# A change to a kernel

A Trainium2 kernel in Tile for eight cores. Each change is traced through the code before it is run; then its result is given, and at the end why.

## The reference

~~~python
import numpy as np
import jax
import jax.numpy as jnp
def _softmax(x, axis=-1):
    return jax.nn.softmax(x, axis=axis)
def _gelu(x):
    return jax.nn.gelu(x, approximate=True)
def _silu(x):
    return jax.nn.silu(x)
def _sigmoid(x):
    return jax.nn.sigmoid(x)
def _layernorm(x, axis=-1, eps=1e-05):
    m = jnp.mean(x, axis=axis, keepdims=True)
    v = jnp.var(x, axis=axis, keepdims=True)
    return (x - m) / jnp.sqrt(v + eps)
def _scatter_add(tgt, idx, src, axis=0):
    return tgt.at[idx].add(src)
def _segment_sum(src, seg, n):
    return jax.ops.segment_sum(src, seg, n)
kernel_name = 'mk_adaln_d1_jaxref_r4_f0587b'
def setup_float32(seed: int=0):
    np.random.seed(seed)
    _w = jnp.asarray
    def _L0_attn_setup():
        import jax, jax.numpy as jnp
        import numpy as np
        B, S, E, H, P = (2, 512, 256, 16, 512)
        HD = E // H
        key = jax.random.key(0)
        ks = jax.random.split(key, 10)
        std = E ** (-0.5)
        x = jax.random.normal(ks[0], (B, S, E), jnp.float32)
        Wq = jax.random.normal(ks[1], (E, E), jnp.float32) * std
        Wk = jax.random.normal(ks[2], (E, E), jnp.float32) * std
        Wv = jax.random.normal(ks[3], (E, E), jnp.float32) * std
        Wo = jax.random.normal(ks[4], (E, E), jnp.float32) * std
        rel_key = jax.random.normal(ks[5], (P, HD), jnp.float32) * 0.02
        z = jnp.zeros((E,), jnp.float32)
        return {'x': x, 'Wq': Wq, 'bq': z, 'Wk': Wk, 'bk': z, 'Wv': Wv, 'bv': z, 'Wo': Wo, 'bo': z, 'rel_key': rel_key}
    _L0_attn_in = _L0_attn_setup()
    def _L0_ffn_setup():
        import jax, jax.numpy as jnp
        import numpy as np
        B, S, D, O, E, K = (2, 512, 256, 256, 8, 2)
        key = jax.random.key(0)
        ks = jax.random.split(key, 6)
        def w(k, shape, fan_in):
            return jax.random.normal(k, shape, jnp.float32) * fan_in ** (-0.5)
        return {'x': jax.random.normal(ks[0], (B, S, D), jnp.float32), 'gate_w': w(ks[1], (E, D), D), 'gate_b': jnp.zeros((E,), jnp.float32), 'w1': w(ks[2], (E, D, O), D), 'b1': jnp.zeros((E, O), jnp.float32), 'w2': w(ks[3], (E, O, O), O), 'b2': jnp.zeros((E, O), jnp.float32), 'w3': w(ks[4], (E, O, O), O), 'b3': jnp.zeros((E, O), jnp.float32)}
    _L0_ffn_in = _L0_ffn_setup()
    _L0_c = _w((lambda *s: np.random.randn(*s).astype(np.float32) * 0.05)(4, 256))
    _L0_wmod = _w((lambda *s: np.random.randn(*s).astype(np.float32) * 0.05)(256, 6 * 256) * 256 ** (-0.5))
    _d = {'L0_attn_x': _L0_attn_in['x'], 'L0_attn_Wq': _L0_attn_in['Wq'], 'L0_attn_bq': _L0_attn_in['bq'], 'L0_attn_Wk': _L0_attn_in['Wk'], 'L0_attn_bk': _L0_attn_in['bk'], 'L0_attn_Wv': _L0_attn_in['Wv'], 'L0_attn_bv': _L0_attn_in['bv'], 'L0_attn_Wo': _L0_attn_in['Wo'], 'L0_attn_bo': _L0_attn_in['bo'], 'L0_attn_rel_key': _L0_attn_in['rel_key'], 'L0_ffn_gate_w': _L0_ffn_in['gate_w'], 'L0_ffn_gate_b': _L0_ffn_in['gate_b'], 'L0_ffn_w1': _L0_ffn_in['w1'], 'L0_ffn_b1': _L0_ffn_in['b1'], 'L0_ffn_w2': _L0_ffn_in['w2'], 'L0_ffn_b2': _L0_ffn_in['b2'], 'L0_ffn_w3': _L0_ffn_in['w3'], 'L0_ffn_b3': _L0_ffn_in['b3'], 'L0_c': _L0_c, 'L0_wmod': _L0_wmod}
    _x0 = _d['L0_attn_x']
    _d['L0_attn_x'] = jax.random.normal(jax.random.fold_in(jax.random.key(0), 1), (4, 2048, 256), dtype=_x0.dtype)
    del _x0
    return _d
def reference_float32(L0_attn_x, L0_attn_Wq, L0_attn_bq, L0_attn_Wk, L0_attn_bk, L0_attn_Wv, L0_attn_bv, L0_attn_Wo, L0_attn_bo, L0_attn_rel_key, L0_ffn_gate_w, L0_ffn_gate_b, L0_ffn_w1, L0_ffn_b1, L0_ffn_w2, L0_ffn_b2, L0_ffn_w3, L0_ffn_b3, L0_c, L0_wmod):
    def _L0_attn_ref(x, Wq, bq, Wk, bk, Wv, bv, Wo, bo, rel_key):
        import jax, jax.numpy as jnp
        import numpy as np
        B, S, E, H, P = (2, 512, 256, 16, 512)
        HD = E // H
        b, s, e = x.shape
        p, hd = rel_key.shape
        h = e // hd
        scale = hd ** (-0.5)
        def split_heads(t):
            return t.reshape(b, s, h, hd).transpose(0, 2, 1, 3)
        q = split_heads(x @ Wq + bq)
        k = split_heads(x @ Wk + bk)
        v = split_heads(x @ Wv + bv)
        scores = jnp.einsum('bhid,bhjd->bhij', q, k)
        rel = jnp.einsum('bhid,pd->bhip', q, rel_key)
        i = jnp.arange(s)[:, None]
        j = jnp.arange(s)[None, :]
        rel_idx = jnp.clip(j - i + p - 1, 0, p - 1)
        bias = jnp.take_along_axis(rel, jnp.broadcast_to(rel_idx[None, None], (b, h, s, s)), axis=3)
        causal = j <= i
        logits = jnp.where(causal[None, None], (scores + bias) * scale, -jnp.inf)
        attn = jax.nn.softmax(logits, axis=-1)
        out = jnp.einsum('bhij,bhjd->bhid', attn, v)
        out = out.transpose(0, 2, 1, 3).reshape(b, s, e)
        return out @ Wo + bo
    def _L0_ffn_ref(x, gate_w, gate_b, w1, b1, w2, b2, w3, b3):
        import jax, jax.numpy as jnp
        import numpy as np
        B, S, D, O, E, K = (2, 512, 256, 256, 8, 2)
        probs = jax.nn.softmax(x @ gate_w.T + gate_b, axis=-1)
        _, topi = jax.lax.top_k(probs, K)
        onehot = jax.nn.one_hot(topi, E, dtype=probs.dtype)
        cw = jnp.einsum('bske,bsk->bse', onehot, probs[..., :K])
        out = jnp.zeros(x.shape[:2] + (O,), x.dtype)
        for e in range(E):
            h = jax.nn.relu(x @ w1[e] + b1[e])
            h = jax.nn.relu(h @ w2[e] + b2[e])
            h = h @ w3[e] + b3[e]
            out = out + cw[..., e:e + 1] * h
        return out
    x = L0_attn_x
    mod = (_silu(L0_c) @ L0_wmod).reshape(L0_c.shape[0], 6, 1, -1)
    sa, ca, ga, sb, cb, gb = (mod[:, 0], mod[:, 1], mod[:, 2], mod[:, 3], mod[:, 4], mod[:, 5])
    ga = (2 * (ga >= 0) - 1) * jnp.maximum(jnp.abs(ga), 0.25)
    gb = (2 * (gb >= 0) - 1) * jnp.maximum(jnp.abs(gb), 0.25)
    h = _layernorm(x, axis=-1) * (1 + ca) + sa
    x = x + ga * _L0_attn_ref(h, L0_attn_Wq, L0_attn_bq, L0_attn_Wk, L0_attn_bk, L0_attn_Wv, L0_attn_bv, L0_attn_Wo, L0_attn_bo, L0_attn_rel_key)
    h = _layernorm(x, axis=-1) * (1 + cb) + sb
    x = x + gb * _L0_ffn_ref(h, L0_ffn_gate_w, L0_ffn_gate_b, L0_ffn_w1, L0_ffn_b1, L0_ffn_w2, L0_ffn_b2, L0_ffn_w3, L0_ffn_b3)
    return x
_drawn_inputs = setup_float32
def setup_float32(seed=0):
    import zlib
    import numpy as np
    out = dict(_drawn_inputs(seed))
    spreads = {'L0_attn_bq': (0.0, 2.0),
     'L0_attn_bk': (0.0, 2.0),
     'L0_attn_bv': (0.0, 0.305),
     'L0_attn_bo': (0.0, 0.323),
     'L0_ffn_gate_b': (0.0, 0.611),
     'L0_ffn_b1': (0.0, 2.0),
     'L0_ffn_b2': (0.0, 2.0),
     'L0_ffn_b3': (0.0, 0.8)}
    factors = {'L0_attn_rel_key': 53.731, 'L0_ffn_w1': 2.689}
    for name, (base, spread) in spreads.items():
        noise = np.random.default_rng([zlib.crc32(name.encode()), seed]).standard_normal(out[name].shape)
        drawn = base * np.exp(spread * noise) if base else spread * noise
        out[name] = jnp.asarray(drawn.astype(out[name].dtype))
    for name, factor in factors.items():
        out[name] = (out[name] * factor).astype(out[name].dtype)
    return out
def setup_inputs():
    return {k: jnp.asarray(v).astype(jnp.bfloat16) for k, v in setup_float32(0).items()}
def reference(**inputs):
    out = reference_float32(**{k: v.astype(jnp.float32) for k, v in inputs.items()})
    return jax.tree.map(lambda v: v.astype(jnp.bfloat16), out)
~~~

## The kernel

This version passes the check below.

~~~python
from collections import deque
import concourse.bass as bass
import concourse.tile as tile
from concourse import mybir
AF = mybir.ActivationFunctionType
ALU = mybir.AluOpType
BF = mybir.dt.bfloat16
F32 = mybir.dt.float32
U32 = mybir.dt.uint32
I32 = mybir.dt.int32
PSUM = bass.MemoryType.PSUM
NT = 8
EPS = 1e-5
BIG = 3.0e38
def input_shard_spec():
    b = ("core_a", "core_b")
    return {"L0_attn_x": (b, None, None), "L0_c": (b, None)}
def bc(ap, axis, n):
    a = ap.unsqueeze(axis)
    shape = list(a.shape)
    shape[axis] = n
    return a.to_broadcast(shape)
class Sub:
    def __init__(self, ap):
        self.ap = ap
    def __getitem__(self, idx):
        return self.ap if idx == slice(None) else self.ap[idx]
def kernel(tc, ins, outs):
    nc = tc.nc
    V, S, G, PE = nc.vector, nc.scalar, nc.gpsimd, nc.tensor
    x = ins["L0_attn_x"]
    out = outs[0]
    rho_sp = nc.sync.partition_id() % 2
    rho_pool = nc.gpsimd.partition_id() % 2
    rho_dve = nc.vector.partition_id() % 2
    from contextlib import ExitStack
    with ExitStack() as es:
        pool = lambda name, bufs, **k: es.enter_context(tc.tile_pool(name=name, bufs=bufs, **k))
        cst = pool("cst", 1)
        wk = pool("wk", 2)
        pn = pool("pn", 2)
        pf = pool("pf", 24)
        psS = pool("psS", 3, space=PSUM)
        psM = pool("psM", 2, space=PSUM)
        tail = [False]
        def ps(shape, dt=F32, name="m"):
            if tail[0] and name[:2] == "pl":
                a = psS.tile([128, 2, 4, 128], F32, name=name, tag="s")
                n = 1
                for d in shape[1:]:
                    n *= d
                v = a[:, 0].rearrange("p a b -> p (a b)")[:, 0:n]
                if len(shape) == 4:
                    v = v.rearrange("p (a b c) -> p a b c", a=shape[1], b=shape[2])
                return Sub(v)
            return psM.tile(shape, dt, name=name, tag="m")
        ev = [nc.dram_tensor(f"ev{t}", [128, 8, 256], BF) for t in range(NT)]
        qd = [nc.dram_tensor(f"qd{t}", [128, 256], BF) for t in range(NT)]
        cwd = [nc.dram_tensor(f"cwd{t}", [8, 128], BF) for t in range(NT)]
        es.enter_context(tc.manual_schedule(engines={PE.engine, S.engine, G.engine}))
        xn = {}
        def load_x(t):
            a = wk.tile([128, 2, 256], BF, name="xn", tag="xn", bufs=3)
            nc.sync.dma_start(out=a[:], in_=x[0, 256 * t:256 * t + 256, :].rearrange("(b p) f -> p b f", p=128))
            xn[t] = a
        def load(nm, shape, src, pl=cst, eng=nc.sync, **kw):
            a = pl.tile(shape, BF, name=nm, **kw)
            eng.dma_start(out=a[:], in_=src)
            return a
        spm = tc.manual_schedule(engines={nc.sync.engine, V.engine})
        spm.__enter__()
        load_x(0)
        cT = load("cT", [128, 2], ins["L0_c"][0, :].rearrange("(k p) -> p k", p=128), eng=nc.scalar)
        wm_src = ins["L0_wmod"][:, :].rearrange("(k p) o -> p k o", p=128)
        wmc = [load("wmod0", [128, 2, 512], wm_src[:, :, 0:512], pf, nc.scalar, tag="F")]
        rk = ins["L0_attn_rel_key"]
        rkt = load("rkt", [128, 4, 16], rk[:, :].rearrange("(b p) d -> p b d", p=128))
        wsrc = lambda nm: ins["L0_attn_" + nm][:, :].rearrange("(k p) o -> p k o", p=128)
        Wk = load("Wk", [128, 2, 256], wsrc("Wk"))
        Wq = load("Wq", [128, 2, 256], wsrc("Wq"), eng=nc.scalar)
        bqT = load("bqT", [128, 2], ins["L0_attn_bq"][:].rearrange("(j p) -> p j", p=128), eng=nc.scalar)
        load_x(1)
        Wv = load("Wv", [128, 2, 256], wsrc("Wv"))
        NB = 34
        def wmod(k, lo, n):
            assert lo % 512 + n <= 512
            return wmc[lo // 512][:, k, lo % 512:lo % 512 + n]
        L, W = {}, {}
        def bulk_loads():
            stk = L['stk'] = cst.tile([NB, 128], BF, name="stk")
            nc.sync.dma_start(out=stk[0:16, :], in_=ins["L0_ffn_b1"][:, :].rearrange("e (k p) -> (e k) p", p=128))
            nc.sync.dma_start(out=stk[16:32, :], in_=ins["L0_ffn_b2"][:, :].rearrange("e (k p) -> (e k) p", p=128))
            nc.sync.dma_start(out=stk[32:34, :], in_=ins["L0_attn_bv"][:].rearrange("(k p) -> k p", p=128))
            for i in (1, 2):
                wmc.append(load(f"wmod{i}", [128, 2, 512], wm_src[:, :, 512 * i:512 * i + 512], pf, tag="F"))
            Wo = L['Wo'] = load("Wo", [128, 2, 256], wsrc("Wo"))
            bo = L['bo'] = load("bo", [128, 256], ins["L0_attn_bo"][None, :].to_broadcast([128, 256]))
            xo = L['xo'] = cst.tile([128, NT, 256], BF, name="xo")
            nc.sync.dma_start(
                out=xo[:].unsqueeze(2),
                in_=x[0].rearrange("(t n two) f -> n t two f", two=2, t=NT)[:, :, bass.ds(rho_sp, 1), :])
            load_x(2)
            gw = L['gw'] = load("gw", [8, 256], ins["L0_ffn_gate_w"][:, :])
            gb8 = L['gb8'] = load("gb8", [128, 8], ins["L0_ffn_gate_b"][None, :].to_broadcast([128, 8]))
            for i in (1, 2, 3):
                W[i] = cst.tile([128, 8, 2, 256], BF, name=f"w{i}")
                for e in range(0, 8, 2):
                    nc.sync.dma_start(out=W[i][:, e:e + 2],
                                      in_=ins[f"L0_ffn_w{i}"][e:e + 2].rearrange("e (k p) o -> p e k o", p=128))
            b3 = L['b3'] = load("b3", [8, 256], ins["L0_ffn_b3"][:, :])
        idf = cst.tile([128, 128], F32, name="idf")
        V.memset(idf[:], 1.0)
        G.affine_select(out=idf[:], in_=idf[:], pattern=[[-1, 128]], compare_op=ALU.is_equal, fill=0.0,
                        base=0, channel_multiplier=1)
        idb = cst.tile([128, 128], BF, name="idb")
        G.tensor_copy(idb[:], idf[:])
        mhalf = cst.tile([128, 2], F32, name="mhalf")
        V.memset(mhalf[:], -0.5)
        idf1 = cst.tile([128, 1], F32, name="idf1")
        V.memset(idf1[:], 1.0)
        RTp = cst.tile([128, 832], BF, name="RTp")
        V.memset(RTp[:], 0.0)
        V.memset(RTp[:, bass.ds(160 + rho_dve, 1)], 0.0)
        sel8 = cst.tile([128, 8, 8, 16], BF, name="sel8")
        ii = cst.tile([128, 1], I32, name="ii")
        G.iota(ii[:], pattern=[[0, 1]], base=0, channel_multiplier=1)
        i4 = cst.tile([128, 16, 8], I32, name="i4")
        G.iota(i4[:], pattern=[[0, 16], [1, 8]], base=0, channel_multiplier=0)
        G.tensor_copy(sel8[:], bc(idb[:].rearrange("p (i d) -> p i d", d=16), 2, 8))
        def late_early():
            W0 = cst.tile([128, 130], F32, name="W0")
            G.memset(W0[:], 1.0)
            G.affine_select(out=W0[:], in_=W0[:], pattern=[[1, 130]], compare_op=ALU.is_ge, fill=0.0,
                            base=0, channel_multiplier=-1)
            G.tensor_copy(msk[:], W0[:, bass.ds(rho_pool, 64, 2)])
            for b0, b1 in ((0, 2), (2, 16)):
                G.memset(Vh[:, b0:b1, :, 16:17], 1.0)
                G.memset(Vh[:, b0:b1, 16, 0:16], 0.0)
            G.iota(iota8[:], pattern=[[1, 8]], base=0, channel_multiplier=0, allow_small_or_imprecise_dtypes=True)
        msk = cst.tile([128, 64], BF, name="msk")
        Kt = cst.tile([128, 2, 2048], BF, name="Kt")
        Vt = cst.tile([128, 16, 17 * 17], BF, name="Vt")
        Vh = Vt[:].rearrange("p b (h d) -> p b h d", d=17)
        iota8 = cst.tile([128, 8], F32, name="iota8")
        silb = cst.tile([128, 2], BF, name="silb")
        mA = cst.tile([128, 4], F32, name="mA")
        T = cst.tile([128, 768], BF, name="T")
        QZ, B8 = {}, {}
        def modmm(p, lo, n):
            for m in range(n):
                for k in range(2):
                    PE.matmul(p[:, m:m + 1], wmod(k, lo + 128 * m, 128), silb[:, k:k + 1],
                              start=(k == 0), stop=(k == 1))
        def ln(srcs, dst, t0=False):
            nb = len(srcs)
            mv = wk.tile([128, nb, 2], F32, name="mv", tag="mv", bufs=3)
            for b in range(nb):
                st = wk.tile([128, 6], F32, name="st", tag="st", bufs=4)
                V.bn_stats(st[:], srcs[b])
                V.bn_aggr(mv[:, b, :], st[:])
            ve = wk.tile([128, nb], F32, name="ve", tag="ve", bufs=3)
            rs = wk.tile([128, nb], F32, name="rs", tag="rs", bufs=3)
            G.tensor_scalar(ve[:], mv[:, :, 1], EPS, None, ALU.add)
            G.tensor_tensor(rs[:], ve[:], mhalf[:, 0:nb], ALU.pow)
            def fin():
                for b in range(nb):
                    V.tensor_scalar(dst[b], srcs[b], mv[:, b, 0:1], rs[:, b:b + 1], ALU.subtract, ALU.mult)
            return fin
        def make_qz(t, Q):
            QZ[t] = wk.tile([128, 2, 2, 128], BF, name="QZ", tag="QZ")
            for c in range(2):
                V.tensor_scalar(QZ[t][:, c], Q[:], par[:, c:c + 1], None, ALU.mult)
        def load_b8(t):
            B8[t] = wk.tile([128, 4, 2, 2, 128], BF, name="B8", tag="B8")
            for c in range(8):
                nc.sync.dma_start(out=B8[t][16 * c:16 * c + 16].rearrange("p r c j n -> p (r c) (j n)"),
                                  in_=qd[t][:, :].rearrange("(h d) x -> d h x", d=16))
        def mask_b8(t):
            v = B8[t][:].rearrange("p r c j n -> p (r c j) n")
            for i in range(2):
                V.tensor_tensor(v[:, 8 * i:8 * i + 8], v[:, 8 * i:8 * i + 8], bc(mask8[:], 1, 8), ALU.mult)
        def proj_tasks(t):
            st = {}
            early = t < 3
            def a():
                if t + 2 < NT and t > 0:
                    load_x(t + 2)
                xh = wk.tile([128, 2, 256], BF, name="xh", tag="xh")
                st["fin"] = ln([xn[t][:, b, :] for b in range(2)], [xh[:, b, :] for b in range(2)])
                st["xh"] = xh
            def a2():
                st["fin"]()
            def b():
                xh = st["xh"]
                p = ps([128, 2, 2, 128], BF, name="pxT")
                for k in range(2):
                    for b in range(2):
                        PE.transpose(p[:, k, b, :], xh[:, b, 128 * k:128 * k + 128], idb[:])
                hT = wk.tile([128, 2, 256], BF, name="hT", tag="hT")
                for k in range(2):
                    src = p[:, k].rearrange("p b n -> p (b n)")
                    if early and k == 1:
                        S.activation(hT[:, k, :], src, AF.Identity, bias=mA[:, k:k + 1], scale=mA[:, 2 + k:3 + k])
                    else:
                        V.tensor_scalar(hT[:, k, :], src, mA[:, 2 + k:3 + k], mA[:, k:k + 1], ALU.mult, ALU.add)
                hq = wk.tile([128, 2, 128], BF, name="hq", tag="hq")
                V.tensor_copy(hq[:], hT[:, :, bass.ds(rho_dve, 128, 2)])
                st["hT"], st["hq"] = hT, hq
            def kk():
                hT = st["hT"]
                p = ps([128, 2, 256], name="pK")
                for j in range(2):
                    for k in range(2):
                        PE.matmul(p[:, j, :], Wk[:, k, 128 * j:128 * j + 128], hT[:, k, :],
                                  start=(k == 0), stop=(k == 1))
                if early:
                    S.copy(Kt[:, :, 256 * t:256 * t + 256], p[:])
                else:
                    V.tensor_copy(Kt[:, :, 256 * t:256 * t + 256], p[:])
            def q():
                hq = st["hq"]
                p = ps([128, 2, 128], name="pQ")
                for j in range(2):
                    for k in range(2):
                        PE.matmul(p[:, j, :], Wq[:, k, 128 * j:128 * j + 128], hq[:, k, :], start=(k == 0), stop=(k == 1))
                Q = wk.tile([128, 2, 128], BF, name="Q", tag="Q")
                V.tensor_tensor(Q[:], p[:], bc(bqT[:], 2, 128), ALU.add)
                st["Q"] = Q
                make_qz(t, Q)
            def s8(r):
                def f():
                    if r == 0:
                        B8[t] = wk.tile([128, 4, 2, 2, 128], BF, name="B8", tag="B8")
                    p = ps([128, 2, 256], name="pS8")
                    for c in range(2):
                        PE.matmul(p[:, c, :], sel8[:, 2 * r + c].rearrange("p a d -> p (a d)"),
                                  st["Q"][:].rearrange("p j n -> p (j n)"), start=True, stop=True)
                    src = p[:].rearrange("p c (j n) -> p (c j) n", j=2)
                    dst = B8[t][:, r].rearrange("p c j n -> p (c j) n")
                    if r % 2 == t % 2:
                        S.copy(dst, src)
                        src = dst
                    V.tensor_tensor(dst, src, bc(mask8[:], 1, 4), ALU.mult)
                return f
            def s8d():
                nc.sync.dma_start(out=qd[t][:, :], in_=st["Q"][:].rearrange("p j n -> p (j n)"))
                load_b8(t)
            def s8m():
                mask_b8(t)
            def v():
                hT = st["hT"]
                p = ps([128, 2, 256], name="pV")
                for b in range(2):
                    for k in range(2):
                        PE.matmul(p[:, b, :], hT[:, k, 128 * b:128 * b + 128], Wv[:, k, :],
                                  start=(k == 0), stop=(k == 1))
                (S.copy if early else V.tensor_copy)(Vh[:, 2 * t:2 * t + 2, 0:16, 0:16], p[:].rearrange("p b (h d) -> p b h d", h=16))
            def qs():
                nc.sync.dma_start(out=qd[t][:, :], in_=st["Q"][:].rearrange("p j n -> p (j n)"))
            if t < 2:
                return [(a, 0.0), (a2, 0.0), (b, 0.3), (q, .3)], [(kk, .55), (s8(0), .27), (s8(1), .27), (v, .55), (s8(2), .27), (s8(3), .27), (qs, 0.)]
            return [(a, 0.0), (a2, 0.0), (b, 0.3), (q, .3), (s8d, 0.)], [(kk, .55), (v, .55), (s8m, 0.)]
        PN, PF = {}, {}
        deferred = []
        def steps(t):
            nn = min(5, 2 * t + 1)
            far = [("far", kb) for kb in range(2 * t - 4)]
            near = [("half", nn)] + [("near", d) for d in range(nn - 1, -1, -1)]
            return far + near if t < NT - 1 else far[:4] + near + far[4:]
        def scores(t, kind, i, rowmax=None, mxT=None):
            s = [psS.tile([128, 2, 4, 128], F32, name="s", tag="s") for _ in range(2)]
            if kind == "far":
                ops = [(i, slice(0, 128), slice(0, 128))]
            else:
                ops = [(2 * t + u - i, slice(64 * u, 64 * u + 64), slice(64 - 64 * u, 128 - 64 * u))
                       for u in ([1] if kind == "half" else [1, 0])]
            bias = kind == "near" or (kind == "half" and i <= 4)
            def rel(X):
                for a in range(8):
                    w0 = 640 - 16 * a - 128 * i
                    for r in (2 * X, 2 * X + 1):
                        o = s[X][:, r % 2].rearrange("p m (u n) -> p m u n", u=2)
                        b = B8[t][:, r].rearrange("p c j (u n) -> p (c j) u n", u=2)
                        if kind == "half":
                            o, b = o[:, :, 0], b[:, :, 1]
                        else:
                            b = b[:, :, ::-1]
                        PE.matmul(o[..., 8 * a:8 * a + 8], T[:, w0:w0 + 128], b[..., 8 * a:8 * a + 8],
                                  start=(X == 0 and a == 0), stop=(X == 1), skip_group_check=True)
            if bias:
                rel(0)
            for j in range(2):
                for kb, qs, os in ops:
                    for r in range(4):
                        PE.matmul(s[r // 2][:, r % 2].rearrange("p (c j) n -> p c j n", c=2)[:, :, j, os],
                                  Kt[32 * r:32 * r + 32, j, 128 * kb:128 * kb + 128],
                                  QZ[t][32 * r:32 * r + 32, :, j, qs],
                                  start=(j == 0 and kb == ops[0][0] and not (bias and r < 2)),
                                  stop=not (bias and r >= 2), tile_position=(32 * r, 0), skip_group_check=True)
            if bias:
                rel(1)
            safe = rowmax is not None or mxT is not None
            if mxT is not None:
                for r in range(4):
                    for m in range(4):
                        o = s[r // 2][:, r % 2, m]
                        w = mxT[:]
                        if kind == "half":
                            o, w = o[:, 0:64], w[:, 64:128]
                        elif kind == "near":
                            o = o.rearrange("p (u n) -> p u n", u=2)
                            w = w.rearrange("p (u n) -> p u n", u=2)[:, ::-1]
                        PE.matmul(o, D["nsel"][:, 4 * r + m:4 * r + m + 1].to_broadcast([32, 128]), w,
                                  start=False, stop=True, skip_group_check=True)
            if safe and kind == "near" and i == 0:
                for r in range(4):
                    v = s[r // 2][:, r % 2].rearrange("p m (u n) -> p (m u) n", u=2)
                    V.tensor_tensor(v, v, bc(D["negm"][:], 1, 8), ALU.add)
            if rowmax is not None:
                for r in range(4):
                    a, b = rowmax[r][:], s[r // 2][:, r % 2]
                    if kind == "half":
                        a, b = a[:, :, 64:128], b[:, :, 0:64]
                    elif kind == "near":
                        a = a.rearrange("p m (u n) -> p m u n", u=2)[:, :, ::-1]
                        b = b.rearrange("p m (u n) -> p m u n", u=2)
                    V.tensor_tensor(a, a, b, ALU.max)
                return
            for X in range(2):
                if kind == "far":
                    pt = pf.tile([128, 8, 128], BF, name="F", tag="F")
                    PF.setdefault((t, i), []).append(pt)
                    S.activation(pt[:].rearrange("p a n -> p (a n)"), s[X][:].rearrange("p r m n -> p (r m n)"),
                                 AF.Exp, scale=0.25)
                    continue
                if (t, X) not in PN:
                    PN[t, X] = pn.tile([128, 8, 6 * 128], BF, name="N", tag="N")
                dst = PN[t, X]
                src = s[X][:].rearrange("p r m n -> p (r m) n")
                if kind == "half":
                    S.activation(dst[:, :, 128 * i + 64:128 * i + 128], src[:, :, 0:64], AF.Exp, scale=0.25)
                else:
                    S.activation(dst[:, :, 128 * i + 64:128 * i + 192], src, AF.Exp, scale=0.25)
                    if i == 0 and not safe:
                        v = dst[:, :, 64:192].rearrange("p a (u n) -> p a u n", u=2)
                        deferred.append(lambda v=v: V.tensor_tensor(v, v, bc(bc(msk[:], 1, 2), 1, 8), ALU.mult))
        OT = {}
        def pv_mm(t, kbs, o, ms, first):
            top = 2 * t + 1
            for kb in kbs:
                qs = slice(64, 128) if kb == top else slice(0, 128)
                for m in ms:
                    for r in range(4):
                        h = 8 * (m % 2) + 2 * r + m // 2
                        if kb < 2 * t - 4:
                            mov = PF[t, kb][r // 2][:, 4 * (r % 2) + m, :]
                        else:
                            sl = 128 * (top - kb)
                            mov = PN[t, r // 2][:, 4 * (r % 2) + m, sl + qs.start:sl + 128]
                        PE.matmul(o[32 * r:32 * r + 32, m - ms[0], qs], Vt[:, kb, 17 * h:17 * h + 32], mov,
                                  start=(first and m == ms[0]), stop=True,
                                  tile_position=(0, 32 * r), skip_group_check=True)
                first = False
        def pv_chunk(t, kbs, st, first, last):
            def g():
                if first:
                    st["o"] = ps([128, 4, 128], name="pO")
                pv_mm(t, kbs, st["o"], [0, 1, 2, 3], first)
                if last:
                    OT[t] = wk.tile([128, 4, 128], BF, name="OT", tag="OT")
                    V.tensor_copy(OT[t][:, 0:2], st["o"][:, 0:2])
                    S.copy(OT[t][:, 2:4], st["o"][:, 2:4])
            return g, .22 + .27 * len(kbs)
        def pv_tasks(t):
            st = {}
            def f(m):
                def g():
                    if m == 0:
                        OT[t] = wk.tile([128, 4, 128], BF, name="OT", tag="OT")
                    st["o"] = ps([128, 1, 128], name="pO")
                    pv_mm(t, range(2 * t + 2), st["o"], [m], True)
                    V.tensor_copy(OT[t][:, m], st["o"][:, 0])
                return g, .22 + .066 * (2 * t + 2)
            return [f(m) for m in range(4)]
        D = {}
        def late_consts():
            def a():
                p = ps([128, NB], BF, name="pst")
                PE.transpose(p[:], stk[:], idb[0:NB, 0:NB])
                bT = cst.tile([128, NB], BF, name="bT")
                V.tensor_copy(bT[:], p[:])
                D["bT"] = bT
                p = ps([128, 4], name="pmB")
                modmm(p, 768, 4)
                mB = cst.tile([128, 4], F32, name="mB")
                V.tensor_copy(mB[:, 0:2], p[:, 0:2])
                V.tensor_scalar(mB[:, 2:4], p[:, 2:4], 1.0, None, ALU.add)
                D["mB"] = mB
            def gate(nm, lo):
                def f():
                    p = ps([128, 256], name="pg")
                    for k in range(2):
                        PE.matmul(p[:], silb[:, k:k + 1].to_broadcast([128, 128]), wmod(k, lo, 256),
                                  start=(k == 0), stop=(k == 1))
                    s = wk.tile([128, 256], F32, name="gs", tag="gs", bufs=1)
                    V.tensor_scalar(s[:], p[:], 0.0, None, ALU.is_ge)
                    g = cst.tile([128, 256], F32, name=nm)
                    V.scalar_tensor_tensor(g[:], p[:], 0.25, s[:], ALU.max, ALU.mult)
                    V.tensor_scalar(s[:], p[:], 0.0, None, ALU.is_lt)
                    a = wk.tile([128, 256], F32, name="gabs", tag="gabs", bufs=1)
                    V.scalar_tensor_tensor(a[:], p[:], -0.25, s[:], ALU.min, ALU.mult)
                    G.tensor_tensor(g[:], g[:], a[:], ALU.add)
                    D[nm] = g
                return f
            def b():
                bT = D["bT"]
                p = ps([128, 256], name="pbo")
                for k in range(2):
                    PE.matmul(p[:], bT[:, 32 + k:33 + k].to_broadcast([128, 128]), Wo[:, k, :],
                              start=(k == 0), stop=(k == 1))
                s = wk.tile([128, 256], F32, name="bos", tag="gs", bufs=1)
                V.tensor_tensor(s[:], p[:], bo[:], ALU.add)
                D["gbo"] = cst.tile([128, 256], F32, name="gbo")
                V.tensor_tensor(D["gbo"][:], s[:], D["ga"][:], ALU.mult)
                p = ps([128, 2, 8], BF, name="pgw")
                for k in range(2):
                    PE.transpose(p[:, k, :], gw[:, 128 * k:128 * k + 128], idb[0:8, 0:8])
                D["gwT"] = cst.tile([128, 2, 8], F32, name="gwT")
                V.tensor_copy(D["gwT"][:], p[:])
            return [(a, .6), (gate("ga", 512), .3), (b, .4), (gate("gb", 1280), .3)]
        def late_moe():
            def a():
                bT = D["bT"]
                nb1 = cst.tile([128, 8, 2], BF, name="nb1")
                V.tensor_scalar(nb1[:].rearrange("p e k -> p (e k)"), bT[:, 0:16], -1.0, None, ALU.mult)
                D["nb1"] = nb1
                p = ps([128, 8, 2], name="pb2")
                for e in range(8):
                    for m in range(2):
                        for k in range(2):
                            PE.matmul(p[:, e, m:m + 1], W[2][:, e, k, 128 * m:128 * m + 128],
                                      bT[:, 2 * e + k:2 * e + k + 1], start=(k == 0), stop=(k == 1))
                b2p = cst.tile([128, 8, 2], F32, name="b2p")
                V.tensor_tensor(b2p[:].rearrange("p e m -> p (e m)"), p[:].rearrange("p e m -> p (e m)"),
                                bT[:, 16:32], ALU.add)
                nb2 = cst.tile([128, 8, 2], F32, name="nb2")
                V.tensor_scalar(nb2[:], b2p[:], -1.0, None, ALU.mult)
                D["nb2"] = nb2
                ZB = cst.tile([128, 8, 2, 8], BF, name="ZB")
                G.memset(ZB[:], 0.0)
                for e in range(8):
                    G.tensor_copy(ZB[:, e, :, e], b2p[:, e, :])
                D["ZB"] = ZB
            def b():
                p = ps([8, 256], name="pb3")
                for e in range(8):
                    for k in range(2):
                        PE.matmul(p[:], D["ZB"][:, e, k, :], W[3][:, e, k, :],
                                  start=(e == 0 and k == 0), stop=(e == 7 and k == 1))
                b3p = cst.tile([8, 256], BF, name="b3p")
                V.tensor_tensor(b3p[:], p[:], b3[:], ALU.add)
                D["b3p"] = b3p
            return [(a, 1.8), (b, 1.7)]
        X2, H2, CWB, CWT = {}, {}, {}, {}
        def post_tasks(t):
            st = {}
            def a():
                p = ps([128, 2, 2, 4, 32], BF, name="pOt")
                for m in range(4):
                    PE.transpose(p[:, m // 2, m % 2].rearrange("p r c -> p (r c)"), OT[t][:, m, :], idb[:])
                rl = wk.tile([128, 2, 2, 4], F32, name="rl", tag="rl")
                V.reciprocal(rl[:].rearrange("p c j r -> p (c j) r"), p[:, :, :, :, 16].rearrange("p c j r -> p (c j) r"))
                at = wk.tile([128, 2, 4, 2, 16], BF, name="at", tag="at")
                for j in range(2):
                    V.tensor_tensor(at[:, j].rearrange("p r c d -> p c r d"), p[:, :, j, :, 0:16],
                                    bc(rl[:, :, j], 3, 16), ALU.mult)
                st["at"] = at
                if "okall" in D:
                    rlf = rl[:].rearrange("p c j r -> p (c j r)")
                    ok = wk.tile([128, 16], F32, name="ok", tag="ok")
                    G.tensor_scalar(ok[:], rlf, 1e-28, None, ALU.is_ge)
                    okh = wk.tile([128, 16], F32, name="okh", tag="okh")
                    G.tensor_scalar(okh[:], rlf, 1e28, None, ALU.is_le)
                    G.tensor_tensor(ok[:], ok[:], okh[:], ALU.mult)
                    G.tensor_tensor(D["okall"][:], D["okall"][:], ok[:], ALU.mult)
                xb = wk.tile([128, 256], F32, name="xb", tag="xb")
                G.tensor_tensor(xb[:], xo[:, t, :], D["gbo"][:], ALU.add)
                st["xb"] = xb
            def b():
                af = st["at"][:].rearrange("p j r c d -> p (j r c d)")
                p = ps([128, 2, 128], BF, name="paT")
                for k in range(2):
                    PE.transpose(p[:, k, :], af[:, 128 * k:128 * k + 128], idb[:])
                aT = wk.tile([128, 2, 128], BF, name="aT", tag="aT")
                V.tensor_copy(aT[:], p[:])
                st["aT"] = aT
            def c():
                p = ps([128, 256], name="pWo")
                for k in range(2):
                    PE.matmul(p[:], st["aT"][:, k, :], Wo[:, k, :], start=(k == 0), stop=(k == 1))
                tmp = wk.tile([128, 256], F32, name="tmp", tag="tmp", bufs=1)
                V.tensor_tensor(tmp[:], p[:], D["ga"][:], ALU.mult)
                X2[t] = wk.tile([128, 256], F32, name="x2", tag="x2", bufs=6)
                V.tensor_tensor(X2[t][:], tmp[:], st["xb"][:], ALU.add)
                xh = wk.tile([128, 256], F32, name="xh2", tag="xh2")
                st["fin"] = ln([X2[t][:]], [xh[:]])
                st["xh"] = xh
            def c2():
                st["fin"]()
            def d():
                p = ps([128, 2, 128], name="ph2")
                for k in range(2):
                    PE.transpose(p[:, k, :], st["xh"][:, 128 * k:128 * k + 128], idf[:])
                h32 = wk.tile([128, 2, 128], F32, name="h32", tag="h32")
                for k in range(2):
                    V.tensor_scalar(h32[:, k, :], p[:, k, :], D["mB"][:, 2 + k:3 + k], D["mB"][:, k:k + 1],
                                    ALU.mult, ALU.add)
                g0, n, _ = grp[t]
                if t == g0:
                    H2[g0] = wk.tile([128, 2, 256], BF, name="h2T", tag="h2T", bufs=3)
                G.tensor_copy(H2[g0][:, :, 128 * (t - g0):128 * (t - g0) + 128], h32[:])
                st["h32"] = h32
            def e():
                p = ps([128, 8], name="pgate")
                for k in range(2):
                    PE.matmul(p[:], st["h32"][:, k, :], D["gwT"][:, k, :], start=(k == 0), stop=(k == 1))
                lg = wk.tile([128, 8], F32, name="lg", tag="lg")
                V.tensor_tensor(lg[:], p[:], gb8[:], ALU.add)
                mx = wk.tile([128, 8], F32, name="mx", tag="mx")
                V.max(mx[:], lg[:])
                nm = wk.tile([128, 1], F32, name="nm", tag="nm")
                V.tensor_scalar(nm[:], mx[:, 0:1], -1.0, None, ALU.mult)
                ix = wk.tile([128, 8], U32, name="ix", tag="ix")
                V.max_index(ix[:], mx[:], lg[:])
                ixf = wk.tile([128, 2], F32, name="ixf", tag="ixf")
                V.tensor_copy(ixf[:], ix[:, 0:2])
                st.update(lg=lg, nm=nm, ixf=ixf)
            def e1():
                lg, nm, ixf = st["lg"], st["nm"], st["ixf"]
                ex = wk.tile([128, 8], F32, name="ex", tag="ex")
                sm = wk.tile([128, 1], F32, name="sm", tag="sm")
                S.activation(ex[:], lg[:], AF.Exp, bias=nm[:], accum_out=sm[:])
                st.update(ex=ex, sm=sm, ixf=ixf)
            def e2():
                ex, sm, ixf = st["ex"], st["sm"], st["ixf"]
                rc = wk.tile([128, 1], F32, name="rc", tag="rc")
                V.reciprocal(rc[:], sm[:])
                pr = wk.tile([128, 2], F32, name="pr", tag="pr")
                V.tensor_scalar(pr[:], ex[:, 0:2], rc[:], None, ALU.mult)
                c1 = wk.tile([128, 8], F32, name="c1", tag="c1")
                V.tensor_scalar(c1[:], iota8[:], ixf[:, 0:1], pr[:, 0:1], ALU.is_equal, ALU.mult)
                c2 = wk.tile([128, 8], F32, name="c2", tag="c2")
                V.tensor_scalar(c2[:], iota8[:], ixf[:, 1:2], pr[:, 1:2], ALU.is_equal, ALU.mult)
                cw = wk.tile([128, 8], BF, name="cw", tag="cw")
                V.tensor_tensor(cw[:], c1[:], c2[:], ALU.add)
                st["cw"] = cw
            def f():
                p = ps([8, 128], BF, name="pcw")
                PE.transpose(p[:], st["cw"][:], idb[:])
                CWT[t] = wk.tile([8, 128], BF, name="cwT", tag="cwT", bufs=8)
                V.tensor_copy(CWT[t][:], p[:])
                g0, n, _ = grp[t]
                if t == g0:
                    CWB[g0] = wk.tile([128, 8, 256], BF, name="cwb", tag="cwb", bufs=2)
                nc.sync.dma_start(out=cwd[t][:, :], in_=CWT[t][:])
                nc.sync.dma_start(out=CWB[g0][:, :, 128 * (t - g0):128 * (t - g0) + 128],
                                  in_=cwd[t][:, :].unsqueeze(0).to_broadcast([128, 8, 128]))
            def g():
                if grp[t][0] + grp[t][1] == t + 1:
                    moe.extend(moe_tasks(grp[t][0]))
            return [(a, .4), (b, .2), (c, .3), (c2, 0.), (d, .5), (e, .2), (e1, 0.), (e2, 0.), (f, .1), (g, 0.)]
        grp = {}
        for g0, n in ((0, 2), (2, 2), (4, 2), (6, 1), (7, 1)):
            for t in range(g0, g0 + n):
                grp[t] = (g0, n, 2 // n)
        def moe_tasks(t0):
            _, n, ne = grp[t0]
            nt = 128 * n
            h1, h2 = {}, {}
            def layer(i, e0, src):
                p = ps([128, ne, 2, nt], name=f"pl{i}")
                for ee in range(ne):
                    for m in range(2):
                        for k in range(2):
                            PE.matmul(p[:, ee, m, :], W[i][:, e0 + ee, k, 128 * m:128 * m + 128], src(ee, k),
                                      start=(k == 0), stop=(k == 1))
                return p[:].rearrange("p e m n -> p (e m) n")
            def relu(dst, p, nb, e0):
                V.tensor_tensor(dst[:].rearrange("p e m n -> p (e m) n"), p,
                                bc(nb[:, e0:e0 + ne, :].rearrange("p e m -> p (e m)"), 2, nt), ALU.max)
            def l1(e0):
                def f():
                    p = layer(1, e0, lambda ee, k: H2[t0][:, k, 0:nt])
                    h1[e0] = wk.tile([128, ne, 2, nt], BF, name="h1", tag="h1", bufs=4)
                    relu(h1[e0], p, D["nb1"], e0)
                return f
            def l2(e0):
                def f():
                    p = layer(2, e0, lambda ee, k: h1[e0][:, ee, k, :])
                    hh = wk.tile([128, ne, 2, nt], BF, name="hh", tag="hh", bufs=2)
                    relu(hh, p, D["nb2"], e0)
                    h2[e0] = wk.tile([128, ne, 2, nt], BF, name="h2", tag="h2", bufs=9)
                    G.tensor_tensor(h2[e0][:], hh[:], bc(CWB[t0][:, e0:e0 + ne, 0:nt], 2, 2), ALU.mult)
                return f
            st = {}
            def l3(t, part):
                ts = slice(128 * (t - t0), 128 * (t - t0) + 128)
                def f():
                    if part == 0:
                        st[t] = ps([128, 256], name="pl3")
                    p = st[t]
                    for e in range(4 * part, 4 * part + 4):
                        for k in range(2):
                            PE.matmul(p[:], h2[e // ne * ne][:, e % ne, k, ts], W[3][:, e, k, :],
                                      start=(e == 0 and k == 0), stop=False)
                    if part == 0:
                        return
                    PE.matmul(p[:], CWT[t][:], D["b3p"][:], start=False, stop=True)
                    y = wk.tile([128, 256], F32, name="y", tag="y", bufs=1)
                    V.tensor_tensor(y[:], p[:], D["gb"][:], ALU.mult)
                    mine = wk.tile([128, 256], BF, name="mine", tag="mine")
                    V.tensor_tensor(mine[:], y[:], X2[t][:], ALU.add)
                    st["mine", t] = mine
                return f
            def send(t):
                def f():
                    cc = cur[0]
                    inc = cc.remote_dma_broadcast_einops(ev[t][:, :, :], st["mine", t][:], remote_sem=cc.sems[t],
                                                         repeat="R p f -> S p R f")
                    cc.wait_inc(cc.sems[t], inc, acquire=[ev[t][:, :, :]])
                    nc.sync.dma_start(
                        out=out[:, 256 * t:256 * t + 256, :].rearrange("b (p r) f -> p b r f", r=2),
                        in_=ev[t][:, :, :].rearrange("p (b r) f -> p b r f", r=2))
                return f
            C = .46
            E = list(range(0, 8, ne))
            q = [(l1(E[0]), C), (l1(E[1]), C)]
            for i in range(2, len(E)):
                q += [(l1(E[i]), C), (l2(E[i - 2]), C)]
            q += [(l2(E[-2]), C), (l2(E[-1]), C)]
            for t in range(t0, t0 + n):
                q += [(l3(t, 0), .9), (l3(t, 1), .95), (send(t), 0.)]
            return q
        th = cst.tile([128, 2], F32, name="th")
        S.activation(th[:], cT[:], AF.Tanh, scale=0.5)
        sil = cst.tile([128, 2], F32, name="sil")
        pr0, pr1 = proj_tasks(0), proj_tasks(1)
        pr0, qr0 = pr0
        pr1, qr1 = pr1
        i2 = cst.tile([128, 1], I32, name="i2")
        V.tensor_scalar(i2[:], ii[:], 4, 1, ALU.logical_shift_right, ALU.bitwise_and)
        par = cst.tile([128, 2], F32, name="par")
        for c in range(2):
            V.tensor_scalar(par[:, c:c + 1], i2[:], c, None, ALU.is_equal)
        i3 = cst.tile([128, 1], I32, name="i3")
        V.tensor_scalar(i3[:], ii[:], 4, None, ALU.logical_shift_right)
        mask8 = cst.tile([128, 128], BF, name="mask8")
        V.tensor_tensor(mask8[:], i3[:].to_broadcast([128, 128]), i4[:].rearrange("p a b -> p (a b)"), ALU.is_equal)
        pr0[0][0]()
        NTd = wk.tile([128, 4, 8, 16], BF, name="NTd", tag="NTd", bufs=1)
        V.tensor_copy(NTd[:], bc(rkt[:], 2, 8))
        p = ps([128, 4, 128], BF, name="pT")
        for b in range(4):
            PE.transpose(p[:, b, :], NTd[:, b].rearrange("p a d -> p (a d)"), idb[:])
        R0c = cst.tile([128, 1], F32, name="R0c")
        V.tensor_copy(R0c[:], p[:, 0, 0:1])
        V.tensor_scalar(RTp[:, bass.ds(160 + rho_dve, 512)], p[:].rearrange("p b n -> p (b n)"), R0c[:], None,
                        ALU.subtract)
        for c in range(8):
            nc.sync.dma_start(out=T[16 * c:16 * c + 16, :], in_=RTp[16 * c:16 * c + 16, 31 - 2 * c:799 - 2 * c])
        V.tensor_scalar(sil[:], th[:], 1.0, 0.5, ALU.add, ALU.mult)
        V.tensor_tensor(silb[:], sil[:], cT[:], ALU.mult)
        p = ps([128, 4], name="pmA")
        modmm(p, 0, 4)
        V.tensor_copy(mA[:, 0:2], p[:, 0:2])
        V.tensor_scalar(mA[:, 2:4], p[:, 2:4], 1.0, None, ALU.add)
        pr0[1][0]()
        pr0[2][0]()
        pr0[3][0]()
        qr0[0][0]()
        for i in (1, 2, 4, 5):
            qr0[i][0]()
        bulk_loads()
        stk, Wo, bo, xo, gw, gb8, b3 = (L[n] for n in ('stk', 'Wo', 'bo', 'xo', 'gw', 'gb8', 'b3'))
        pr1[0][0]()
        pr1[1][0]()
        spm.__exit__(None, None, None)
        late_early()
        D["okall"] = cst.tile([128, 16], F32, name="okall")
        G.memset(D["okall"][:], 1.0)
        flags = cst.tile([128, 8, 16], BF, name="flags")
        evs = [ev[t][:, :, :] for t in range(NT)]
        ccx = tc.collective(replica_groups=[list(range(8))], shared_outs=evs + [flags[:]], sems=NT + 1)
        cur = [ccx.__enter__()]
        moe, pv, proj, proj2, late, chains = deque(), deque(), deque(), deque(), deque(), []
        proj.extend(pr1[2:])
        proj.append(qr0[3])
        proj.extend(qr1)
        pend2 = []
        BUDGET = {"far": 1.85, "half": 1.7, "near": .85}
        lock = [False]
        used = [0.0]
        def run(q):
            f, c = q.popleft()
            f()
            used[0] += c
        def run_moe():
            run(moe)
            if moe and moe[0][1] == .95:
                run(moe)
        def run_posts():
            for ch in chains[:2]:
                if ch:
                    run(ch)
                while ch and ch[0][1] == 0. and len(ch) == 1:
                    run(ch)
            while chains and not chains[0]:
                chains.pop(0)
        def exact():
            tail[0] = False
            del D["okall"]
            PN.clear()
            PF.clear()
            ccx = tc.collective(replica_groups=[list(range(8))], shared_outs=evs, sems=NT)
            cur[0] = ccx.__enter__()
            negm = D["negm"] = wk.tile([128, 64], F32, name="negm", tag="negm", bufs=1)
            V.tensor_scalar(negm[:], msk[:], 1.0, BIG, ALU.subtract, ALU.mult)
            nsel = D["nsel"] = wk.tile([32, 16], BF, name="nsel", tag="nsel", bufs=1)
            V.tensor_tensor(nsel[:], idb[0:32, 0:16], idb[0:32, 16:32], ALU.add)
            V.tensor_scalar(nsel[:], nsel[:], -1.0, None, ALU.mult)
            for t in range(NT):
                Q = wk.tile([128, 2, 128], BF, name="Q", tag="Q")
                nc.sync.dma_start(out=Q[:].rearrange("p j n -> p (j n)"), in_=qd[t][:, :])
                make_qz(t, Q)
                load_b8(t)
                mask_b8(t)
                M = [pf.tile([128, 4, 128], F32, name="M", tag="F") for _ in range(4)]
                for r in range(4):
                    V.memset(M[r][:], -BIG)
                for kind, arg in steps(t):
                    scores(t, kind, arg, rowmax=M)
                mx = wk.tile([128, 16], F32, name="rmax", tag="rmax", bufs=1)
                for r in range(4):
                    p = ps([128, 4, 128], name="pM")
                    for m in range(4):
                        PE.transpose(p[:, m, :], M[r][:, m, :], idf[:])
                    V.tensor_reduce(mx[:, 4 * r:4 * r + 4], p[:], mybir.AxisListType.X, ALU.max)
                hl = wk.tile([128, 2, 16], BF, name="hl", tag="hl", bufs=1)
                V.tensor_copy(hl[:, 0], mx[:])
                V.tensor_tensor(hl[:, 1], mx[:], hl[:, 0], ALU.subtract)
                p = ps([32, 128], BF, name="pmT")
                PE.transpose(p[:], hl[:].rearrange("p a h -> p (a h)"), idb[:])
                mxT = wk.tile([32, 128], BF, name="mxT", tag="cwT", bufs=8)
                V.tensor_copy(mxT[:], p[:])
                for kind, arg in steps(t):
                    scores(t, kind, arg, mxT=mxT)
                for f, _ in pv_tasks(t) + post_tasks(t):
                    f()
                while moe:
                    run(moe)
            ccx.__exit__(None, None, None)
        last_avail, last_st, last_done = [], {}, [0]
        for t in range(NT):
            todo = steps(t)
            nfar = max(0, 2 * t - 4)
            if t > 0:
                pv.extend(pv_tasks(t - 1))
                proj2.extend(pend2)
                pend2 = []
                if t + 1 < NT:
                    a, b = proj_tasks(t + 1)
                    proj.extend(a)
                    if 2 < t + 1 < NT - 1:
                        pend2 = b
                    else:
                        proj.extend(b)
            if t == 2:
                late.extend(late_consts())
            if t == 3:
                late.extend(late_moe())
            for i, (kind, arg) in enumerate(todo):
                used[0] = 0.0
                if kind != "far":
                    if pv:
                        for f in deferred:
                            f()
                        deferred.clear()
                        while pv:
                            run(pv)
                        chains.append(deque(post_tasks(t - 1)))
                    while proj2 and t > 0:
                        run(proj2)
                used[0] = 0.0
                late_ops, deferred[:] = deferred[:], []
                scores(t, kind, arg)
                for f in late_ops:
                    f()
                left = len(todo) - i
                budget = BUDGET[kind]
                if proj2:
                    run(proj2)
                if pv and (i > 0 or nfar < 4):
                    run(pv)
                    while pv and len(pv) > nfar - 1 - i:
                        run(pv)
                    if not pv:
                        chains.append(deque(post_tasks(t - 1)))
                for _ in range(-(-len(proj) // left) if t or i else 0):
                    run(proj)
                if len(proj2) > 2:
                    run(proj2)
                if t == NT - 1 and left <= 4:
                    n = -(-len(last_avail) // left)
                    kbs, last_avail = last_avail[:n], last_avail[n:]
                    f, c = pv_chunk(t, kbs, last_st, last_done[0] == 0, False)
                    f()
                    used[0] += c
                    last_done[0] += 1
                if t == NT - 1:
                    top = 2 * t + 1
                    last_avail.extend({"far": [arg], "half": [], "near": [top - 1 - arg] + ([top] if arg == 0 else [])}[kind])
                if late:
                    run(late)
                if t >= 3 or t == 2 and not late:
                    run_posts()
                while moe and "b3p" in D and used[0] + .5 * moe[0][1] < budget and (t < NT - 1 or sum(c for _, c in moe) > 6):
                    run_moe()
            for q in (proj, late):
                while q:
                    run(q)
        for f in deferred:
            f()
        t = NT - 1
        pv_chunk(t, last_avail, last_st, last_done[0] == 0, True)[0]()
        last = deque(post_tasks(t))
        chains.append(last)
        tail[0] = True
        def send_flags():
            okb = wk.tile([128, 16], BF, name="okb", tag="okb", bufs=1)
            G.tensor_copy(okb[:], D["okall"][:])
            inc = cur[0].remote_dma_broadcast_einops(flags[:], okb[:], remote_sem=cur[0].sems[NT], repeat="R p f -> S p R f")
            cur[0].wait_inc(cur[0].sems[NT], inc, acquire=[flags[:]])
        last.insert(1, (send_flags, 0.))
        while chains or moe:
            run_posts()
            used[0] = 0.0
            while moe and used[0] < .9:
                run_moe()
        okm = wk.tile([128, 1], F32, name="okm", tag="okm", bufs=1)
        V.tensor_reduce(okm[:], flags[:], mybir.AxisListType.XY, ALU.min)
        p = ps([1, 1], name="pok")
        PE.matmul(p[:], okm[:], idf1[:], start=True, stop=True)
        bad = wk.tile([1, 1], I32, name="bad", tag="bad", bufs=1)
        V.tensor_scalar(bad[:], p[:], 127.5, None, ALU.is_lt)
        ccx.__exit__(None, None, None)
        rv = nc.values_load(bad[:], min_val=0, max_val=1)
        with tc.If(rv > 0):
            exact()
~~~

## The check

Each version is built for the chip and then run in the instruction-level simulator with its race detector on. The run must end, and the outputs must be finite and agree with the reference within bounds. A version can fail by a data race, a semaphore race, a deadlock, NaN or inf, wrong values, a read of memory that it has not written, or a refusal by the build. The simulator fills memory that was never written with NaN and refuses most reads of bytes that still belong to an earlier tile. Tile gives a tile its slot at its first write; tiles of one tag take their slots in the order in which the code first writes them, while other ready work may be reordered; a deadlock over slots is found when the kernel is built.

## Change 1, to the kernel above

~~~diff
--- before.py
+++ after.py
@@ -695,6 +695,7 @@
         moe, pv, proj, proj2, late, chains = deque(), deque(), deque(), deque(), deque(), []
         proj.extend(pr1[2:])
         proj.append(qr0[3])
+        proj.append(qr0[6])
         proj.extend(qr1)
         pend2 = []
         BUDGET = {"far": 1.85, "half": 1.7, "near": .85}
~~~

### Trace

1. The diff has one hunk. It appends `qr0[6]` to `proj` between `qr0[3]` and `qr1`. No tile, tag, shape or collective semaphore is declared. The places it touches are the closure `qr0[6]`, the tile it reads, the DRAM tensor it writes, the sync DMA queue, and the order and count of `proj`.

2. What is `qr0[6]`? `pr0, qr0 = pr0` unpacks the pair returned under `if t < 2`. The second list is kk(0), s8(0)(1), s8(1)(2), v(3), s8(2)(4), s8(3)(5), qs(6). Seven entries, so index 6 is `(qs, 0.)` and is legal. `run` unpacks `f, c` and adds 0.0 to `used[0]`. `t` and `st` belong to the call `proj_tasks(0)`, so the closure keeps t=0 and its own `st`.

3. Was it already run? The preamble runs `qr0[0][0]()` and then `for i in (1, 2, 4, 5)`; `qr0[3]` goes into `proj`. Index 6 is run nowhere before the change, so `qd[0]` had no writer, although `exact` reads `qd[t]` from t=0 on. After the change there is exactly one writer of `qd[0]`, so no double write arises.

4. The added instruction is `nc.sync.dma_start(out=qd[t][:, :], in_=st["Q"][:].rearrange("p j n -> p (j n)"))`. The source is [128, 2, 128] bf16 seen as [128, 256]; the destination is `qd[0]`, [128, 256] bf16. There is no cast, no PSUM and no transpose. The Trainium skill's DMA page confines casts to GpSimd-issued DMAs, and none occurs here, so the sync queue is legal.

5. Is `st["Q"]` set, and still the live tile? `pr0[3][0]()` is q(0); it writes Q(0) with `V.tensor_tensor(Q[:], p[:], bc(bqT[:], 2, 128), ALU.add)` and sets `st["Q"]`. Tag "Q" is in `wk` with 2 bufs: Q(0) takes one slot and Q(1) the other. The new queue is b(1), q(1), v(0), qs(0), kk(1), s8(0), s8(1), v(1), s8(2), s8(3), qs(1): 11 entries. At its place, qs(0) follows Q(1), which uses the second slot, so Q(0) is not yet displaced.

6. First trip: `steps(0)` has nn=min(5,1)=1, so todo is half 1, near 0. At i=0 the loop bound is 0 because `t or i` is false. At i=1, left=1, so -(-11//1)=11 tasks run, where 10 ran before. All of `proj` drains either way, so no later task moves to another step.

7. Next trip: at t=1, `proj_tasks(2)` is queued and q(2) is the third Q write. It likely reuses Q(0)'s slot. Q(0)'s readers are now make_qz, the four s8 matmul groups, and the DMA qs(0). Could the slot be overwritten under that DMA? Tile orders a slot's new write after all accessors of the old tile, and qs(0) is traced before q(2). The VectorE write of Q(2) therefore waits for the DMA to complete. This is the same lifetime as Q(1) and qs(1), which q(3) displaces.

8. Can that wait close a cycle? qs(0) needs only Q(0), written in the preamble from `pQ`, and `qd[0]`, which has no earlier accessor. It needs nothing from q(2) or later. Around it on sync are the bulk loads, `load_x(3)` and qs(1). `load_x(3)`, issued in pr1's a, reuses xn(0), whose last reader is fin of t=0, already issued on VectorE ahead of it. qs(1) waits for Q(1), from preamble data. `spm.__exit__` comes before this, so sync order is left to the scheduler, constrained by these dependencies. PE, held in written order, receives no new instruction. No cycle appears.

9. Does the write to `qd[0]` race with a reader? `load_b8(t)` in the main path runs only through `s8d`, which exists for t>=2, so `qd[0]` is read only in `exact`. That read is traced later on the same tensor, so Tile makes it wait for the write. The collective lists only `evs` and `flags` as shared; `qd[0]` is core-local and is not among them.

10. Does the value path change? `okall`, `flags`, `bad` and `rv` do not depend on `qd`. With B8(0) made by s8 matmuls as before, the outputs for t=0 use no new bytes. If `exact` is entered, Q for t=0 is now defined data instead of unwritten DRAM.

11. Weighing: the riskiest new access is the late DMA read of Q(0) against q(2)'s reuse of the slot. It is closed by Tile, which orders a slot's new write after all accessors of the old tile, the DMA qs(0) included. The change supplies the missing store for the fallback path and leaves the main results alone. A pass is forecast, with a small remainder for scheduling effects of the extra DMA.

Verdict before the run: it passes the check (chance of passing: 96 in 100).

### Result

The version passed the check.

## Why change 1 passed

A near version produced NaN or inf:

~~~text
concourse.bass_interp.WorkerFailure: Worker process crashed during simulation: 1 (exit code 1), 3 (exit code 1), 4 (exit code 1), 5 (exit code 1), 6 (exit code 1), 7 (exit code 1), 8 (exit code 1)
Worker 1 raised bass_rust.NonfiniteError: qd0 has 32768 nan elements, 100%
(The other workers' errors are in this exception's `raised`, and on stderr.)
~~~

From that version to this one:

~~~diff
--- before.py
+++ after.py
@@ -696,4 +696,5 @@
         proj.extend(pr1[2:])
         proj.append(qr0[3])
+        proj.append(qr0[6])
         proj.extend(qr1)
         pend2 = []
@@ -852,5 +853,5 @@
         PE.matmul(p[:], okm[:], idf1[:], start=True, stop=True)
         bad = wk.tile([1, 1], I32, name="bad", tag="bad", bufs=1)
-        V.tensor_scalar(bad[:], p[:], 1000.0, None, ALU.is_lt)
+        V.tensor_scalar(bad[:], p[:], 127.5, None, ALU.is_lt)
         ccx.__exit__(None, None, None)
         rv = nc.values_load(bad[:], min_val=0, max_val=1)
~~~

The easiest place to break is `qd[0]`. `exact` reads every `qd[t]` from t=0 through `nc.sync.dma_start(out=Q[:]...)` and `load_b8(t)`. The preamble runs `qr0` indices 0, 1, 2, 4 and 5, and index 3 is queued; only `proj.append(qr0[6])` runs `(qs, 0.)` for t=0, the sole store to `qd[0]`.

In the near version that line is absent and the test is `1000.0`. `okm` is a minimum of 0/1 flags and the matmul adds 128 of them, so the sum is at most 128 and `bad` is always 1: `exact` is forced. The message then names `qd0` with 32768 NaN elements, which is 128 x 256, the whole tensor.

With `127.5`, a sum of 128 gives `bad` = 0. The version before change 1 also left `qd[0]` unwritten and passed, so `exact` was likely not entered on these inputs. The passing run thus likely exercised only the new store; `exact` with that store is not run here.

The store itself is safe. Q(0) is written in the preamble, and Tile holds q(2), likely the next user of its slot among two, back until the DMA has read. The rule comes from the code and the message: a DRAM tensor that the kernel declares itself, as `qd[0]` is, needs a writer before the first read of it that runs.

On a chip. No chip run of this version is shown, and a pass in the simulator leaves that open.

The trace in hindsight. Step 3 found what the change repairs, though this pass does not turn on it: no run of index 6 before the change, while `exact` reads `qd[t]` from t=0, so the change supplies the only writer. Step 10 is false as worded: `okall`, and with it `flags`, `bad` and `rv`, depends on `qd[2]` to `qd[7]`, because for t>=2 `s8d` loads `B8[t]` from `qd[t]` and the scores use it. None of them depends on `qd[0]`, the only one that the change writes, so the conclusion of step 10 stands. The recounts hold: 11 entries in `proj` against 10, q(2) as the third write of tag "Q", and the fourth `load_x` returning to the first of three slots. The run settles the doubts of steps 7 and 8 about slot reuse and a cycle for the simulator. It does not settle the fallback's values, which likely did not run. No step rested on left-out lines.

To carry over. When a change adds or drops one call from a hand-indexed task list, list which indices run and match each one's store to every later reader, including readers inside a rarely taken `tc.If` arm, since a passing run need not have entered it.
